# A change to a kernel

A Trainium2 kernel in Tile. Each change is traced through the code before it is run; then its result is given, and at the end why.

## The inputs

From the reference program:

~~~python
kernel_name = 'mk_gnn_preln_d1_gnn_r8_bad59f'
def setup_inputs(seed: int=0):
    np.random.seed(seed)
    _w = jnp.asarray
    def _rec_inputs():
        import jax
        import jax.numpy as jnp
        _gk = jax.random.key(seed)
        x = -0.0003713 + 1 * jax.random.normal(jax.random.fold_in(_gk, 1), (12500, 256), jnp.float32)
        src = jax.random.randint(jax.random.fold_in(_gk, 2), (200000,), 0, 12500, jnp.int32)
        dst = jnp.minimum((12500 * jax.random.uniform(jax.random.fold_in(_gk, 3), (200000,)) ** 2.0).astype(jnp.int32), 99999)
        _o = jnp.argsort(dst, stable=True)
        src = src[_o]
        dst = dst[_o]
        return (x, src, dst)
    x, src, dst = _rec_inputs()
    def _L0_gnn_setup():
        import jax, jax.numpy as jnp
        import numpy as np
        N, HID, HEADS = (6250, 256, 8)
        D = HID // HEADS
        E = 100000
        def _gnn_layer(x, edge_index, Wq, bq, Wk, bk, Wv, bv, Wskip, bskip, gamma, beta):
            n = x.shape[0]
            src, dst = (edge_index[0], edge_index[1])
            q = (x @ Wq + bq).reshape(n, HEADS, D)
            k = (x @ Wk + bk).reshape(n, HEADS, D)
            v = (x @ Wv + bv).reshape(n, HEADS, D)
            logits = jnp.einsum('ehd,ehd->eh', q[dst], k[src]) / jnp.sqrt(jnp.float32(D))
            seg_max = jax.ops.segment_max(logits, dst, num_segments=n)
            expv = jnp.exp(logits - seg_max[dst])
            denom = jax.ops.segment_sum(expv, dst, num_segments=n)
            attn = expv / denom[dst]
            agg = jax.ops.segment_sum(attn[:, :, None] * v[src], dst, num_segments=n)
            out = agg.reshape(n, HID) + (x @ Wskip + bskip)
            h = jax.nn.gelu(out, approximate=False)
            y = x + h
            mu = jnp.mean(y, axis=-1, keepdims=True)
            var = jnp.var(y, axis=-1, keepdims=True)
            return (y - mu) / jnp.sqrt(var + 1e-05) * gamma + beta
        key = jax.random.key(seed)
        ks = jax.random.split(key, 12)
        s = 0.02
        x = jax.random.normal(ks[0], (N, HID), dtype=jnp.float32)
        edge_index = jax.random.randint(ks[1], (2, E), 0, N, dtype=jnp.int64)
        Wq = jax.random.normal(ks[2], (HID, HID), dtype=jnp.float32) * s
        bq = jnp.zeros((HID,), dtype=jnp.float32)
        Wk = jax.random.normal(ks[3], (HID, HID), dtype=jnp.float32) * s
        bk = jnp.zeros((HID,), dtype=jnp.float32)
        Wv = jax.random.normal(ks[4], (HID, HID), dtype=jnp.float32) * s
        bv = jnp.zeros((HID,), dtype=jnp.float32)
        Wskip = jax.random.normal(ks[5], (HID, HID), dtype=jnp.float32) * s
        bskip = jnp.zeros((HID,), dtype=jnp.float32)
        gamma = jnp.ones((HID,), dtype=jnp.float32)
        beta = jnp.zeros((HID,), dtype=jnp.float32)
        return {'x': x, 'edge_index': edge_index, 'Wq': Wq, 'bq': bq, 'Wk': Wk, 'bk': bk, 'Wv': Wv, 'bv': bv, 'Wskip': Wskip, 'bskip': bskip, 'gamma': gamma, 'beta': beta}
    _L0_gnn_all = _L0_gnn_setup()
    _L0_gnn_in = {k: v for k, v in _L0_gnn_all.items() if k in ('Wq', 'bq', 'Wk', 'bk', 'Wv', 'bv', 'Wskip', 'bskip', 'gamma', 'beta')}
    del _L0_gnn_all
    return {'x': x, 'src': src, 'dst': dst, 'L0_gnn_Wq': _L0_gnn_in['Wq'], 'L0_gnn_bq': _L0_gnn_in['bq'], 'L0_gnn_Wk': _L0_gnn_in['Wk'], 'L0_gnn_bk': _L0_gnn_in['bk'], 'L0_gnn_Wv': _L0_gnn_in['Wv'], 'L0_gnn_bv': _L0_gnn_in['bv'], 'L0_gnn_Wskip': _L0_gnn_in['Wskip'], 'L0_gnn_bskip': _L0_gnn_in['bskip'], 'L0_gnn_gamma': _L0_gnn_in['gamma'], 'L0_gnn_beta': _L0_gnn_in['beta']}
~~~

## The kernel

This version passes the check below. Parts that the changes do not touch are left out, as marked.

~~~python
import bisect
import math
from contextlib import ExitStack
import concourse.bass as bass
import concourse.tile as tile
from concourse import mybir
from concourse._compat import with_exitstack
from concourse.bass import ds
from concourse.masks import make_identity
F32 = mybir.dt.float32
BF16 = mybir.dt.bfloat16
I32 = mybir.dt.int32
AF = mybir.ActivationFunctionType
OP = mybir.AluOpType
AX = mybir.AxisListType
# ... lines 16 to 21 left out
P = 128
HEADS = 8
# ... lines 24 to 26 left out
S = 8
K = 3
CH = K * P
# ... lines 30 to 32 left out
USED = {WNN: 30, WN: 60}
# ... lines 34 to 39 left out
ROOM = 128
# ... lines 41 to 43 left out
def gnn_kernel(ctx: ExitStack, tc: tile.TileContext, x, src, dst, Wq, bq, Wk, bk, Wv, bv,
               Wskip, bskip, gamma, beta, out):
    nc = tc.nc
    N, HID = x.shape
    E = src.shape[0]
# ... lines 49 to 56 left out
    dram = ctx.enter_context(tc.tile_pool(name="dram", bufs=1, space=DRAM))
# ... lines 58 to 60 left out
    ident = consts.tile([P, P], F32, name="ident")
# ... lines 62 to 68 left out
    gam = consts.tile([P, HID], F32, name="gam")
# ... lines 70 to 72 left out
    def weights(t, w):
        return nc.sync.dma_start(t, w.rearrange("(c p) n -> p c n", p=P))
    def rows(t, a):
        return nc.scalar.dma_start(t, bass.AP(tensor=a.tensor, offset=a.offset,
                                              ap=[[0, t.shape[0]], [1, HID]]))
    def pieces(b3, b, scale):
        with tc.tile_pool(name="pcs", bufs=1) as pool:
            left = pool.tile([3, 3, HID], F32, name="left")
# ... lines 81 to 105 left out
        ps = psum.tile([P, KC, P], F32, name="ps_t")
# ... lines 107 to 112 left out
        st = pool.tile([P, n, 6], F32, name="st")
# ... lines 114 to 120 left out
    def project(plan, check):
# ... lines 122 to 140 left out
        with tc.tile_pool(name="proj_c", bufs=1) as cpool, \
                tc.tile_pool(name="proj", bufs=2) as pool, \
                tc.tile_pool(name="proj_ps", bufs=2, space=PSUM) as psum:
# ... lines 144 to 163 left out
                    st = pool.tile([P, 4, 6], F32, name="st", bufs=3)
# ... lines 165 to 173 left out
            def spread(g):
                nc.scalar.activation(at[g][3], at[g][1][:, :, 1], AF.Sqrt, bias=eps)
# ... lines 176 to 193 left out
            def turn(i):
                ps = psum.tile([P, KC, P], F32, name="ps_t")
                h = h_of[group[i]][:, i - starts[group[i]], :]
                for c in range(KC):
                    nc.tensor.transpose(ps[:, c, :], h[:, c * P:(c + 1) * P], ident)
                hT = pool.tile([P, KC, P], F32, name="hT", bufs=4)
                nc.scalar.copy(hT, ps)
                return hT
# ... lines 202 to 218 left out
            rooted, waiting, full, ends = [], [], [], [a + n for a, n in zip(starts, sizes)]
            filler, rest = aside(zero, biases), 0
            def stats(g):
                nonlocal measured, summed, counted
                for j in range(starts[g], ends[g]):
                    measure(j)
                for j in range(starts[g], ends[g]):
                    gather_up(j)
                measured = summed = ends[g]
                counted = g + 1
# ... lines 229 to 250 left out
            for i in range(NBLK):
# ... lines 252 to 312 left out
                if rest == 0:
                    rest = next(plan, NBLK)
# ... lines 315 to 319 left out
    def queries(q_tab):
        with tc.tile_pool(name="qry", bufs=2) as pool, \
                tc.tile_pool(name="qry_ps", bufs=2, space=PSUM) as psum:
            for b in range(NBLK):
                h = pool.tile([P, HID], F32, name="h_q")
                nc.sync.dma_start(h, h_tab[b * P:(b + 1) * P, :])
                hT, _ = transposed(pool, psum, h)
# ... lines 327 to 334 left out
    def finish(pool, psum, n, xt, sums, weights, h, b_s, bet, o):
# ... lines 336 to 341 left out
        for b in range(n):
            hT, _ = transposed(pool, psum, h[:, b, :])
# ... lines 344 to 353 left out
        nc.vector.scalar_tensor_tensor(nm, mean, -1.0, rstd, op0=OP.mult, op1=OP.mult)
        for b in range(n):
            nc.scalar.activation(o[:, b, :], o[:, b, :], AF.Identity, scale=rstd[:, b:b + 1],
                                 bias=nm[:, b:b + 1])
        nc.vector.tensor_mul(o, o, gam[:, None, :].to_broadcast([P, n, HID]))
        nc.gpsimd.tensor_add(xt, xt, bet[:, None, :].to_broadcast([P, n, HID]))
        nc.vector.tensor_add(o, o, xt)
# ... lines 361 to 369 stand in the diff
    pl = ctx.enter_context(tc.tile_pool(name="plan", bufs=1))
    flag = pl.tile([1, 3], I32, name="flag")
    idx = pl.tile([P, S, K, NST], I32, name="idx")
    d0_row = pl.tile([1, NST * S], I32, name="d0_row")
    slot_row = pl.tile([1, NSLOT // 2, 4], I32, name="slot_row")
    near = pl.tile([6 * S, S * WN], BF16, name="near")
    near_n = pl.tile([6 * S, 4 * WNN + 4 * WN], BF16, name="near_n")
    e_tab = dram.tile([NST, 6 * S, CH], BF16, name="e_tab")
    pen_tab = dram.tile([NST, 2, S, CH + 1], F32, name="pen_tab")
# ... lines 379 to 385 stand in the diff
    with tc.If(fits > 0) as branch:
        table = dram.tile([S, NT, SUMS], F32, name="table")
        walk_streams(tc, N, HID, NST, KL, many, ident, idx, d0_row, slot_row, near, near_n, e_tab, pen_tab,
                     h_tab, kv_tab, table, x, out, w_q, w_s, one_row, b_q3, b_s3, b_o3,
                     gam, eps)
    with branch.Else():
        gtab = dram.tile([NP + P, SUMS + HEADS], F32, name="gtab")
# ... lines 393 to 395 left out
        with tc.tile_pool(name="gfin", bufs=2) as pool, \
                tc.tile_pool(name="gfin_c", bufs=1) as cpool, \
                tc.tile_pool(name="gfin_ps", bufs=2, space=PSUM) as psum:
# ... lines 399 to 402 left out
            for b0 in range(0, NBLK, NB):
                xt = pool.tile([P, NB, HID], F32, name="x_f")
                sums = pool.tile([P, NB, SUMS], F32, name="sums")
# ... lines 406 to 428 left out
    return bass.AP(tensor=a.tensor, offset=a.offset + first + n - 1, ap=[a.ap[0], [-1, n]])
def fetch_edges(nc, t, a, E, C):
    full, rest = divmod(E, C)
# ... lines 432 to 436 left out
def load_edges(nc, pool, a, E, C, fill, name):
    t = pool.tile([P, C], I32, name=name)
    nc.gpsimd.memset(t, fill)
    fetch_edges(nc, t, a, E, C)
    return t
def load_next(nc, pool, dst, E, C, N):
    nxt = pool.tile([P, 1], I32, name="nxt_i")
    nc.vector.memset(nxt, N)
    starts = E // C if E % C else E // C - 1
# ... lines 446 to 457 stand in the diff
    worst = pool.tile([P, 2], F32, name="worst")
    nc.vector.memset(worst, 0.0)
    zero = ep.tile([1, 1], I32, name="zero_i")
    nc.vector.memset(zero, 0)
    edges = []
    for fill, name in ((N, "edges_i"), (0, "edges_s")):
        edges.append(ep.tile([P, C], I32, name=name))
        nc.gpsimd.memset(edges[-1], fill)
    dst_i, src_i = edges
# ... lines 467 to 473 stand in the diff
                   allow_small_or_imprecise_dtypes=True)
# ... lines 475 to 484 stand in the diff
    nxt_i = load_next(nc, ep, dst, E, C, N)
    fetch_edges(nc, src_i, src, E, C)
    for t in (dst_p, src_p):
        nc.gpsimd.dma_start(t[0:1, :], zero)
    d = ep.tile([P, C + 1], F32, name="chk_d")
    def check():
        nc.scalar.copy(d[:, C:], nxt_i)
# ... lines 492 to 495 left out
        for _ in range(3):
            yield 1
        nc.vector.tensor_reduce(worst[:, 0:1], d[:, :C], AX.X, OP.max)
        for _ in range(3):
            yield 1
    def plan():
        M = slot_row.shape[1] * 2
        due = pool.tile([1, M], I32, name="due")
        nc.gpsimd.iota(due, pattern=[[1, M // 2], [0, 2]], base=0, channel_multiplier=0)
        pad = pool.tile([NST, 1], F32, name="pad")
        nc.gpsimd.memset(pad, PAD)
        for t, a in ((dst_p, dst_i), (src_p, src_i)):
            nc.gpsimd.dma_start(t[1:, 0].rearrange("(p c) -> p c", c=C), a)
# ... lines 509 to 529 stand in the diff
        nc.vector.tensor_copy(at_i, at)
        yield 1
# ... lines 532 to 537 stand in the diff
        def limits(s):
            nc.scalar.activation(past[:, s, :], slot, AF.Relu, scale=-128.0, bias=lim[:, s:s + 1])
        for i in range(2 * S):
            t, tab = ((dch, dst_p), (sch, src_p))[i // S]
            nc.gpsimd.indirect_dma_start(
                out=t[:, i % S, :], out_offset=None, in_=tab[:, :],
                in_offset=bass.IndirectOffsetOnAxis(ap=at_i[:, i % S:i % S + 1], axis=0))
# ... lines 545 to 550 stand in the diff
        d0 = pool.tile([NST, S], F32, name="d0")
        nc.vector.tensor_copy(d0, dch[:, :, 0])
        nc.vector.tensor_copy(d0[0:1, 1:], dch[0:1, 1:, 1])
        nc.vector.memset(d0[0:1, 0:1], 0.0)
        nc.vector.tensor_tensor(d0, d0, last, op=OP.min)
# ... lines 556 to 559 left out
        turn = pool.tile([NST, S], F32, name="turn")
        nc.vector.tensor_copy(turn, dch[:, :, CH - 1])
        nc.vector.tensor_tensor(turn, turn, last, op=OP.min)
# ... lines 563 to 575 left out
        nc.gpsimd.dma_start(d0_row, bass.AP(tensor=d0_d.tensor, offset=d0_d.offset,
                                          ap=[[0, 1], [1, NST * S]]))
# ... lines 578 to 583 left out
        def each(t, a, function, scale, bias):
            for s in range(S):
                nc.scalar.activation(t[:, s], a[:, s], function, scale=scale, bias=bias)
                yield 1
        def row(r):
            return pool.tile([NST, S, CH], BF16, name="row5", bufs=3)
        def stored(r, t):
            nc.gpsimd.dma_start(e_tab[:, r * S:(r + 1) * S, :], t)
# ... lines 592 to 622 left out
        behind = tables()
# ... lines 624 to 638 left out
        line = pool.tile([1, 2, S], F32, name="line")
# ... lines 640 to 644 left out
        bad = pool.tile([1, 3, S], F32, name="bad")
        nc.vector.tensor_sub(bad[:, 0], nn[:, 1:], line[:, 1, :])
        for i, w in enumerate((WNN, WN)):
            nc.vector.tensor_scalar(bad[:, 0, i * 4:i * 4 + 4], bad[:, 0, i * 4:i * 4 + 4],
                                    float(USED[w]), None, op0=OP.is_gt)
        cnt = pool.tile([1, 1, S], F32, name="cnt")
# ... lines 651 to 657 stand in the diff
        done, more_b = done[:, 0], done[:, 1]
        done3 = done.rearrange("o (t s) -> o t s", s=S)
        lead_i = pool.tile([1, S], I32, name="lead_i")
        lead = pool.tile([1, S], F32, name="lead")
        nc.vector.tensor_scalar(lead, cnt[:, 0], float(P - 1), None, op0=OP.add)
# ... lines 663 to 673 left out
        nc.vector.tensor_scalar(full, done, float(P), None, op0=OP.is_ge)
# ... lines 675 to 699 left out
        wide = pool.tile([P, 3, F], F32, name="wide")
        nc.gpsimd.dma_start(wide, bass.AP(tensor=gvu_d.tensor, offset=gvu_d.offset,
                                        ap=[[0, P], [F, 3], [1, F]]))
        num = pool.tile([P, F], F32, name="num")
        nc.gpsimd.iota(num, pattern=[[1, F]], base=0, channel_multiplier=0,
                       allow_small_or_imprecise_dtypes=True)
        k = pool.tile([P, 8], F32, name="k")
        nc.gpsimd.iota(k[:, 0:1], pattern=[[0, 1]], base=0, channel_multiplier=1,
                       allow_small_or_imprecise_dtypes=True)
# ... lines 709 to 734 left out
        ps = psum.tile([1, 3, P], F32, name="ps_w")
# ... lines 736 to 748 left out
        ps = psum.tile([2, P], F32, name="ps_w")
# ... lines 750 to 766 left out
        for _ in behind:
            yield 1
    return plan(), check()
def make_near(tc, near, near_n):
    nc = tc.nc
    wide = S * WN
    with tc.tile_pool(name="near", bufs=1) as pool:
        def iota(t, pattern, base=0):
            nc.gpsimd.iota(t, pattern=pattern, base=base, channel_multiplier=0,
                           allow_small_or_imprecise_dtypes=True)
        pi = pool.tile([6 * S, 2], I32, name="near_p")
        nc.gpsimd.iota(pi, pattern=[[0, 2]], base=0, channel_multiplier=1)
# ... lines 779 to 836 left out
def walk_streams(tc, N, HID, NST, KL, many, ident, idx, d0_row, slot_row, near, near_n, e_tab, pen_tab, h_tab,
                 kv_tab, table, x, out, w_q, w_s, one_row, b_q3, b_s3, b_o3, gam, eps):
    nc = tc.nc
    KV = kv_tab.shape[1]
    SUMS = HID + HEADS
    D = HID // HEADS
    SH = S * HEADS
    KC = HID // P
    NT = table.shape[1]
# ... lines 846 to 848 left out
    def keep(ins):
        before = latest.get(ins.ins.engine)
        if before is not None:
            tc.add_manual_dep(ins.ins, before, mybir.DependencyInfo(
                mybir.DependencyClass.NoSync, mybir.DependencyReason.DATA), reason="kept order")
        latest[ins.ins.engine] = ins.ins.name
        return ins
# ... lines 856 to 859 left out
    class Pair:
# ... lines 861 to 863 left out
        def places(self):
            self.sums = self.pool.tile([P, 2, SUMS], F32, name="sums")
# ... lines 866 to 871 left out
        def fetch(self):
            self.places()
            nodes = loaded(slot_row[0:1, self.m, 0:2], N - P)
            rows = loaded(slot_row[0:1, self.m, 2:4], S * NT - P)
            for b, (node, row) in enumerate(zip(nodes, rows)):
                self.keep(nc.sync.dma_start(self.sums[:, b, :], tab[ds(row, P), :]))
                self.keep(nc.sync.dma_start(self.x[:, b, :], x[ds(node, P), :]))
                self.keep(nc.sync.dma_start(self.h[:, b, :], h_tab[ds(node, P), :]))
        def divisors(self):
            self.den = self.pool.tile([P, 2, HEADS], F32, name="den")
            self.keep(nc.vector.tensor_scalar(self.den, self.sums[:, :, :HEADS], 1e-30, None,
                                              op0=OP.max))
            self.keep(nc.vector.reciprocal(self.den, self.den))
        def turn(self):
            ps = self.ps_h()
            for b in range(2):
                for c in range(KC):
                    self.keep(nc.tensor.transpose(ps[:, b, c, :], self.h[:, b, c * P:(c + 1) * P],
                                                  ident))
            self.hT = self.pool.tile([P, 2, KC, P], F32, name="hT")
            self.keep(nc.scalar.copy(self.hT, ps))
        def divide(self):
            self.keep(nc.vector.tensor_mul(
                self.o.rearrange("p b (h d) -> p b h d", h=HEADS),
                self.sums[:, :, HEADS:].rearrange("p b (h d) -> p b h d", h=HEADS),
                self.den[:, :, :, None].to_broadcast([P, 2, HEADS, D])))
        def skip(self):
            self.ps = self.ps_o()
            self.keep(nc.tensor.matmul(self.ps, one_row, b_s3, start=True, stop=False,
                                       skip_group_check=True))
            for b in range(2):
                for c in range(KC):
                    self.keep(nc.tensor.matmul(self.ps[:, b, :], self.hT[:, b, c, :], w_s[:, c, :],
                                               start=False, stop=False, skip_group_check=True))
        def add(self):
            for b in range(2):
                self.keep(nc.tensor.matmul(self.ps[:, b, :], ident, self.o[:, b, :], start=False,
                                           stop=True, skip_group_check=True))
        def gelu(self):
# ... lines 911 to 920 stand in the diff
            self.rstd = self.pool.tile([P, 2], F32, name="rstd" + self.own, bufs=self.depth)
            self.keep(nc.scalar.activation(self.rstd, self.mv[:, :, 1], AF.Sqrt, bias=eps))
        def factors(self):
            self.nm = self.pool.tile([P, 2], F32, name="nm" + self.own, bufs=self.depth)
            self.keep(nc.vector.reciprocal(self.rstd, self.rstd))
            self.keep(nc.vector.scalar_tensor_tensor(self.nm, self.mv[:, :, 0], -1.0, self.rstd,
                                                     op0=OP.mult, op1=OP.mult))
        def normal(self):
            for b in range(2):
                self.keep(nc.scalar.activation(self.g[:, b, :], self.g[:, b, :], AF.Identity,
                                               scale=self.rstd[:, b:b + 1],
                                               bias=self.nm[:, b:b + 1]))
        def shifted(self):
            self.xb = hot_ps.tile([P, 2, HID], F32, name="ps_hot")
            self.keep(nc.tensor.matmul(self.xb, one_row, b_o3, start=True, stop=False,
                                       skip_group_check=True))
            for b in range(2):
                self.keep(nc.tensor.matmul(self.xb[:, b, :], ident, self.x[:, b, :], start=False,
                                           stop=True, skip_group_check=True))
        def scale(self):
            self.keep(nc.vector.tensor_mul(self.g, self.g,
                                           gam[:, None, :].to_broadcast([P, 2, HID])))
            self.keep(nc.vector.tensor_add(self.y, self.g, self.xb))
        def store(self, b):
            if b == 0 and not self.own:
                self.nodes = loaded(slot_row[0:1, self.m, 0:2], N - P)
            ins = self.keep(nc.sync.dma_start(out[ds(self.nodes[b], P), :], self.y[:, b, :]))
            tc.declare_no_dep(ins.ins, group="stores", reason="a node's row is the same in every block")
            tc.add_to_no_dep_group("stores", ins.ins)
    class Last(Pair):
# ... lines 951 to 954 left out
        def places(self):
# ... lines 956 to 960 left out
            self.o = self.g = self.sums[:, :, HEADS:]
            self.y = self.x
        def fetch_rows(self):
            self.places()
            self.nodes = loaded(slot_row[0:1, self.m, 0:2], N - P)
# ... lines 966 to 971 stand in the diff
            for b, row in enumerate(self.rows):
                self.keep(nc.sync.dma_start(self.sums[:, b, :], tab[ds(row, P), :]))
    rest = []
    with ExitStack() as es:
        def pool_of(name, bufs, **kw):
            return es.enter_context(tc.tile_pool(name=name, bufs=bufs, **kw))
# ... lines 978 to 981 left out
        hot = pool_of("hot", 2)
# ... lines 983 to 997 left out
        def nodes(c):
# ... lines 999 to 1001 left out
        def table_of(function):
            keep(nc.scalar.activation(dummy[:, 1:2], dummy[:, 0:1], function))
        def tiles_of(c):
            return KL if c == NST - 1 else K
        step = [dict() for _ in range(NST + 3)]
        def where(s):
            return (0, NARROW[s], WNN) if s in NARROW else (s // 2 - 1, s % 2 * WN, WN)
# ... lines 1009 to 1018 left out
        def windows(c):
            hw = step[c]["hw"] = hold.tile([P, 3, HID], F32, name="hw")
            for s, node in enumerate(nodes(c)):
                i, at, w = where(s)
# ... lines 1023 to 1049 left out
        def gather(c, j, behind=None):
            t = gath.tile([P, S, KV], F32, name="kv")
            for s in range(S):
# ... lines 1053 to 1055 left out
                if s == 0 and behind:
                    tc.add_manual_dep(ins.ins, behind, mybir.DependencyInfo(
# ... lines 1058 to 1060 left out
        waiting = []
        def gather_row(t, c, j, s, behind):
# ... lines 1063 to 1065 left out
            tc.add_manual_dep(ins.ins, behind, mybir.DependencyInfo(
                mybir.DependencyClass.Sync, mybir.DependencyReason.DATA),
                reason="turn of the gathers")
        def turns(behind, n=1):
            for _ in range(n):
                if waiting:
                    gather_row(*waiting.pop(0), behind)
        def gather_next(c, j):
            if c + 2 < NST and j < tiles_of(c + 2):
                t = gath.tile([P, S, KV], F32, name="kv")
# ... lines 1076 to 1087 left out
        def hot_n(c, j):
            n = near_n.shape[1]
            if j == 0:
                step[c]["to_n"] = hot.tile([P, K, n], F32, name="to_n", bufs=1)
            ps = hot_ps.tile([P, S * WN], F32, name="ps_hot")[:, :n]
            keep(nc.tensor.matmul(ps, step[c]["et"][:, j * P:(j + 1) * P], near_n, start=True,
                                  stop=True))
            turns(latest[PE])
            keep(nc.scalar.activation(step[c]["to_n"][:, j, :], ps, AF.Relu, scale=-1.0,
                                      bias=ones))
# ... lines 1098 to 1108 left out
        def times(c, j, half):
            g = step[c]
            k = g["kv"][j][:, 4 * half:4 * half + 4, :HID].rearrange("p (a b) d -> p a b d", a=2)
            keep(nc.vector.tensor_tensor(k, g["qe", half].rearrange("p b a d -> p a b d"), k,
                                         op=OP.mult))
        def total(c, j):
            g = step[c]
            if j == 0:
                g["L"] = work.tile([P, K, SH], F32, name="L")
            keep(nc.vector.tensor_reduce(g["L"][:, j, :].rearrange("p (s h) -> p s h", s=S),
                                         g["kv"][j][:, :, :HID].rearrange(
                                             "p s (h d) -> p s h d", h=HEADS),
                                         AX.X, OP.add))
# ... lines 1122 to 1125 left out
        def turn(c, j):
            g = step[c]
            g["xt"] = logits
            keep(nc.tensor.transpose(g["xt"][:SH, j * P:(j + 1) * P], g["L"][:, j, :], ident))
            turns(latest[PE])
            if j == 0:
                keep(nc.scalar.copy(g["xt"][:SH, 0:1],
                                    low0 if c == 0 else step[c - 1]["M"][:, CH - 1:]))
        def maxima(c):
            g = step[c]
            n = tiles_of(c) * P
            X, R, pen = g["xt"][:SH, :n], g["xt"][SH:, :n], g["pen"]
# ... lines 1138 to 1144 left out
        def turn_back(c):
            g = step[c]
            for j in range(tiles_of(c)):
                keep(nc.tensor.transpose(weight(j), g["W"][:, j * P:(j + 1) * P],
                                         ident[:SH, :SH]))
            turns(latest[PE])
        def products(c):
            step[c]["vw"] = [work.tile([P, S, SUMS], F32, name="vw", bufs=K) for _ in range(K)]
        def weights(c):
            g = step[c]
            if "vw" not in g:
                products(c)
            keep(nc.scalar.copy(wden[c % 2][0:1], g["kv"][0][0:1, :, HID - HEADS:HID]))
            for j in range(1, tiles_of(c)):
                keep(nc.scalar.copy(g["vw"][j][:, :, :HEADS],
                                    weight(j).rearrange("p (s h) -> p s h", s=S)))
        def weigh(c, j):
# ... lines 1162 to 1170 left out
        def add_up(c, i, tiles=range(K)):
            g = step[c]
            streams = [s for s in range(S) if where(s)[0] == i]
            if tiles[0] == 0:
                g["ps", i] = (hot_ps.tile([P, 2 * HID], F32, name="ps_hot")
                              if i == 1 or i == 2 and c > NST - 3 else
                              ag_ps.tile([P, 2 * HID], F32, name="ps_a"))[:, :SUMS]
            ps = g["ps", i]
            for j in tiles:
                for s in streams:
                    _, at, w = where(s)
                    keep(nc.tensor.matmul(ps[at:at + w, :],
                                          g["to_n"][:, j, i * P + at:i * P + at + w],
                                          g["vw"][j][:, s, :], start=j == 0,
                                          stop=j == tiles_of(c) - 1, skip_group_check=True))
            turns(latest[PE])
            if tiles[-1] < tiles_of(c) - 1:
                return
            if i == 0:
                g["sums"] = work.tile([P, 3, SUMS], F32, name="sums_w", bufs=1)
                g["nodes"] = nodes(c)
            keep(nc.scalar.copy(g["sums"][:, i, :], ps))
            if c + 1 < NST:
                for s in streams:
                    at = where(s)[1]
                    keep(nc.scalar.copy(step[c + 1]["kv"][0][0:1, s, HID - HEADS:],
                                        ps[at:at + 1, :]))
            for s in streams:
                _, at, w = where(s)
                keep(nc.sync.dma_start(table[s, ds(g["nodes"][s], USED[w]), :],
                                       g["sums"][at + 1:at + 1 + USED[w], i, :]))
        due = {}
        for m in range(NPAIR):
            due.setdefault(min(NST, FIN_FIRST + m * FIN_RATE // 32), []).append(m)
        assert all(len(ms) == 1 for c, ms in due.items() if c < NST)
        rest = due.get(NST - 1, []) + due.get(NST, [])
        extra = [m for m in rest if m >= SURE]
        rest = [m for m in rest if m < SURE]
# ... lines 1209 to 1222 left out
        for half in range(2):
# ... lines 1224 to 1242 left out
        assert len(rest) <= 4
        lasts, banks = [], {}
        def room(i):
            if i % 2 == 0:
                room.tile = gath.tile([P, S, KV], F32, name="kv").rearrange("p s d -> p (s d)")
            half = S * KV // 2
            return room.tile[:, i % 2 * half:i % 2 * half + half]
        def bank(i):
            def get():
                if i % 2 == 0:
                    banks[i // 2] = qe_ps.tile([P, 2, 2, HID], F32, name="ps_qe")
                return banks[i // 2][:, i % 2]
            return get
        def last(i):
            if i < len(rest):
                lasts.append(Last(fin, rest[i], room(i),
                                  lambda: hot_ps.tile([P, 2, KC, P], F32, name="ps_hot"),
                                  bank(i), keep))
                lasts[i].fetch_rows()
        pair = before = None
        for c in range(NST - 1):
            pair_next = None
            if c in due:
                pair_next = Pair(fin, due[c][0],
                                 lambda: hot_ps.tile([P, 2, KC, P], F32, name="ps_hot"),
# ... lines 1268 to 1272 left out
            for half in range(2):
                times(c, K - 1, half)
                spread(c + 1, 0, half)
            if before:
                before.factors()
                before.normal()
                before.shifted()
            total(c, K - 1)
            if c:
# ... lines 1282 to 1288 stand in the diff
            turn(c, K - 1)
            if before:
                before.scale()
                before.store(0)
            if c:
                add_up(c - 1, 0, range(K - 1, K))
                add_up(c - 1, 1)
            maxima(c)
            if c:
                add_up(c - 1, 2)
            turn_back(c)
# ... lines 1300 to 1305 stand in the diff
                pair.skip()
            for half in range(2):
                times(c + 1, 0, half)
                spread(c + 1, 1, half)
            total(c + 1, 0)
            weigh(c, 0)
            gather_next(c, 0)
            if pair:
                table_of(AF.Gelu)
                pair.divide()
            if pair_next:
# ... lines 1317 to 1325 stand in the diff
                queries(c + 2, 0)
            if pair:
                pair.gelu()
            turn(c + 1, 0)
            if c + 2 < NST:
                turn_windows(c + 2, 1)
                hot_e(c + 2, 0)
                queries(c + 2, 1)
                for i in range(1, S // 2):
# ... lines 1335 to 1347 stand in the diff
            add_up(c, 0, range(K - 1))
            if c + 2 < NST:
# ... lines 1350 to 1359 stand in the diff
                pair.root()
                table_of(AF.Exp)
# ... lines 1362 to 1445 stand in the diff
            with tc.If(many > 0):
                for m in extra:
                    p = Pair(fin, m, lambda: hot_ps.tile([P, 2, KC, P], F32, name="ps_hot"),
                             lambda: ag_ps.tile([P, 2 * HID], F32, name="ps_a").rearrange(
                                 "p (b d) -> p b d", b=2), lambda ins: ins)
                    for stage in (p.fetch, p.turn, p.skip, p.divisors, p.divide, p.add, p.gelu,
# ... lines 1452 to 1455 left out
def walk_partitions(tc, src, dst, N, NP, HID, ident, flag, q_tab, kv_tab, table, dram):
    nc = tc.nc
    E = src.shape[0]
    KV = kv_tab.shape[1]
    D = HID // HEADS
    SUMS = HID + HEADS
    ROW = SUMS + HEADS
    T = 8
    C = -(-E // (P * T)) * T
    NCHUNK = C // T
    NBLK = NP // P
# ... lines 1467 to 1473 left out
    with tc.tile_pool(name="zero", bufs=1) as pool:
# ... lines 1475 to 1487 left out
    same = edge.tile([P, C], F32, name="same")
    slot = edge.tile([P, C], I32, name="slot")
    label = edge.tile([P, 2], F32, name="label")
    with tc.tile_pool(name="prep", bufs=1) as pool:
# ... lines 1492 to 1498 left out
        nc.gpsimd.iota(own, pattern=[[0, 1]], base=NP, channel_multiplier=1,
                       allow_small_or_imprecise_dtypes=True)
# ... lines 1501 to 1513 left out
    small = walk.enter_context(tc.tile_pool(name="small", bufs=3))
# ... lines 1515 to 1529 left out
    for c in range(NCHUNK):
# ... lines 1531 to 1533 left out
        X = small.tile([P, HEADS, T + 1], F32, name="X")
# ... lines 1535 to 1546 left out
        R = small.tile([P, HEADS, T + 1], F32, name="R")
# ... lines 1548 to 1582 left out
    with tc.tile_pool(name="mrg", bufs=1) as pool, \
            tc.tile_pool(name="mrg_ps", bufs=1, space=PSUM) as psum:
        firsts = pool.tile([P, ROW], F32, name="firsts")
        ld = nc.sync.dma_start(firsts, table[NP:, :])
        for s in scatters[-6 * T:]:
            tc.add_manual_dep(ld.ins, s.ins.name,
# ... lines 1589 to 1593 left out
        ps = psum.tile([P, 2, P], F32, name="ps_lab")
# ... lines 1595 to 1603 left out
        wide = pool.tile([P, HEADS, P], F32, name="wide")
# ... lines 1605 to 1623 left out
        step = pool.tile([P, P], F32, name="step")
        nc.gpsimd.iota(step, pattern=[[-1, P]], base=0, channel_multiplier=1,
                       allow_small_or_imprecise_dtypes=True)
# ... lines 1627 to 1629 left out
        before = pool.tile([P, 2, P], F32, name="before")
# ... lines 1631 to 1634 left out
        where = pool.tile([P, 2], F32, name="where")
        nc.vector.scalar_tensor_tensor(where, prior, float(OFF), label, op0=OP.mult, op1=OP.add)
# ... lines 1637 to 1650 left out
def sort_edges(tc, src_i, dst_i, sorted_d, ident, nblk):
    nc = tc.nc
    C = dst_i.shape[1]
    with tc.tile_pool(name="srt", bufs=1) as one, tc.tile_pool(name="srt2", bufs=2) as two, \
            tc.tile_pool(name="srt_ps", bufs=1, space=PSUM) as psum:
        lane = one.tile([P, P], F32, name="lane")
        nc.gpsimd.iota(lane, pattern=[[1, P]], base=0, channel_multiplier=0,
                       allow_small_or_imprecise_dtypes=True)
        step = one.tile([P, P], F32, name="s_step")
        nc.gpsimd.iota(step, pattern=[[1, P]], base=0, channel_multiplier=-1,
                       allow_small_or_imprecise_dtypes=True)
        above = one.tile([P, P], F32, name="above")
        below = one.tile([P, P], F32, name="below")
        nc.vector.tensor_scalar(above, step, 0.0, None, op0=OP.is_gt)
        nc.vector.tensor_scalar(below, step, 0.0, None, op0=OP.is_lt)
# ... lines 1666 to 1676 left out
        base = one.tile([P, nblk], F32, name="base")
# ... lines 1678 to 1694 left out
        nc.tensor.matmul(ps_a, above, base, start=True, stop=True)
        nc.tensor.matmul(ps_b, ones, base, start=True, stop=True)
# ... lines 1697 to 1720 left out
            at = two.tile([P, 1], I32, name="at")
            nc.vector.tensor_add(at, pos[:, 0:1], pos[:, 1:2])
            nc.vector.tensor_add(base, base, ps)
            pair = two.tile([P, 2], I32, name="pair")
# ... lines 1725 to 1754 left out
~~~

## The check

Each version is built for the chip and then run in the instruction-level simulator with its race detector on. The run must end, and the outputs must be finite and agree with the reference within bounds. A version can fail by a data race, a semaphore race, a deadlock, NaN or inf, wrong values, a read of memory that it has not written, or a refusal by the build. The simulator fills memory that was never written with NaN and refuses most reads of bytes that still belong to an earlier tile. Tile gives a tile its slot at its first write; tiles of one tag take their slots in the order in which the code first writes them, while other ready work may be reordered; a deadlock over slots is found when the kernel is built.

## Change 1, to the kernel above

~~~diff
--- before.py
+++ after.py
@@ -361,9 +361,9 @@
     LEN = -(-E // S)
     NST = -(-(LEN + LEN // 128) // (CH - 1))
     KL = next(n for n in range(1, K + 1)
-              if (NST - 1) * (CH - 1) + n * P - 1 - LEN >= min(ROOM, NST * (CH - 1) - LEN))
-    assert KL > 1
-    SLACK = (NST - 1) * (CH - 1) + KL * P - 1 - LEN
+              if S * ((NST - 1) * (CH - 1) + n * P - 1) - E >= ROOM)
+    assert KL == 1
+    HOLDS = (NST - 1) * (CH - 1) + KL * P - 1
     NT = NP + P
     NSLOT = (NBLK + S - 1) // 2 * 2
     assert NSLOT <= P
@@ -379,7 +379,7 @@
     with tc.tile_pool(name="pln", bufs=1) as pool, tc.tile_pool(name="pln_e", bufs=1) as ep, \
             tc.tile_pool(name="pln_ps", bufs=1, space=PSUM) as psum:
         with tc.manual_schedule():
-            project(*make_plan(tc, pool, ep, psum, src, dst, N, LEN, NST, SLACK, NT, dram, ident,
+            project(*make_plan(tc, pool, ep, psum, src, dst, N, HOLDS, NST, NT, dram, ident,
                                flag, idx, d0_row, slot_row, e_tab, pen_tab))
     fits = nc.values_load(flag[0:1, 0:1], min_val=0, max_val=1)
     many = nc.values_load(flag[0:1, 2:3], min_val=0, max_val=1)
@@ -446,12 +446,13 @@
     nc.gpsimd.dma_start(nxt[:starts], bass.AP(tensor=dst.tensor, offset=dst.offset + C,
                                               ap=[[C, starts], [1, 1]]))
     return nxt
-def make_plan(tc, pool, ep, psum, src, dst, N, LEN, NST, SLACK, NT, dram, ident, flag, idx, d0_row,
+def make_plan(tc, pool, ep, psum, src, dst, N, HOLDS, NST, NT, dram, ident, flag, idx, d0_row,
               slot_row, e_tab, pen_tab):
     nc = tc.nc
     E = src.shape[0]
     STEP = CH - 1
-    C = -(-max(E, (S - 1) * LEN + SLACK + STEP * NST + 1) // P)
+    SPARE = S * HOLDS - E
+    C = -(-max(E, (S - 1) * HOLDS + STEP * NST + 1) // P)
     dst_p = dram.tile([1 + P * C, 1], I32, name="dst_p")
     src_p = dram.tile([1 + P * C, 1], I32, name="src_p")
     d0_d = dram.tile([NST, S], I32, name="d0_d")
@@ -467,7 +468,7 @@
     ones = pool.tile([NST, S, CH], BF16, name="row_ones")
     nc.gpsimd.memset(ones, 1.0)
     begin = pool.tile([NST, S + 1], F32, name="begin")
-    nc.gpsimd.iota(begin[:, :S], pattern=[[LEN, S]], base=0, channel_multiplier=0,
+    nc.gpsimd.iota(begin[:, :S], pattern=[[HOLDS, S]], base=-SPARE - 1, channel_multiplier=0,
                    allow_small_or_imprecise_dtypes=True)
     step = pool.tile([NST, 1], F32, name="step")
     nc.gpsimd.iota(step, pattern=[[0, 1]], base=0, channel_multiplier=STEP,
@@ -475,10 +476,13 @@
     slot = pool.tile([NST, CH], F32, name="slot_n")
     nc.gpsimd.iota(slot, pattern=[[1, CH]], base=0, channel_multiplier=0,
                    allow_small_or_imprecise_dtypes=True)
-    hd = ep.tile([NST, S - 1, SLACK + 1], I32, name="hd")
+    nth = pool.tile([NST, SPARE + 1], F32, name="nth")
+    nc.gpsimd.iota(nth, pattern=[[1, SPARE + 1]], base=1, channel_multiplier=0,
+                   allow_small_or_imprecise_dtypes=True)
+    hd = ep.tile([NST, S - 1, SPARE + 2], I32, name="hd")
     ld = ep.tile([NST, 1], I32, name="ld")
-    nc.gpsimd.dma_start(hd, bass.AP(tensor=dst.tensor, offset=dst.offset + LEN - 1,
-                                  ap=[[0, NST], [LEN, S - 1], [1, SLACK + 1]]))
+    nc.gpsimd.dma_start(hd, bass.AP(tensor=dst.tensor, offset=dst.offset + HOLDS - SPARE - 1,
+                                  ap=[[0, NST], [HOLDS, S - 1], [1, SPARE + 2]]))
     nc.gpsimd.dma_start(ld, bass.AP(tensor=dst.tensor, offset=dst.offset + E - 1,
                                   ap=[[0, NST], [1, 1]]))
     fetch_edges(nc, dst_i, dst, E, C)
@@ -509,21 +513,27 @@
         for r in (3, 4):
             nc.gpsimd.dma_start(e_tab[:, r * S:(r + 1) * S, :], ones)
         yield LANDED
-        hf = ep.tile([NST, S - 1, SLACK + 1], F32, name="hf")
+        hf = ep.tile([NST, S - 1, SPARE + 2], F32, name="hf")
         for a in (0, 4):
             nc.scalar.copy(hf[:, a:min(a + 4, S - 1)], hd[:, a:min(a + 4, S - 1)])
             yield 1
-        last = pool.tile([NST, S], F32, name="last")
-        nc.vector.tensor_copy(last[:, :S - 1], hf[:, :, 0])
-        nc.vector.tensor_copy(last[:, S - 1:], ld)
-        nc.vector.tensor_tensor(hf[:, :, 1:], hf[:, :, 1:],
-                                hf[:, :, 0:1].to_broadcast([NST, S - 1, SLACK]), op=OP.is_equal)
-        yield 2
-        more = pool.tile([NST, S - 1], F32, name="more")
-        nc.vector.tensor_reduce(more, hf[:, :, 1:], AX.X, OP.add)
-        yield 2
+        mark = pool.tile([NST, S - 1, SPARE + 1], F32, name="mark", tag="wide")
+        fit = pool.tile([NST, S - 1, SPARE + 1], F32, name="fit", tag="row5", bufs=3)
+        top = pool.tile([NST, S], F32, name="top")
+        nc.vector.memset(top[:, 0:1], float(SPARE + 1))
+        nc.vector.tensor_tensor(mark, hf[:, :, 1:], hf[:, :, :SPARE + 1], op=OP.not_equal)
+        yield 1
+        nc.vector.tensor_tensor(mark, mark, nth[:, None, :].to_broadcast([NST, S - 1, SPARE + 1]),
+                                op=OP.mult)
+        yield 1
+        for s in range(1, S):
+            nc.vector.scalar_tensor_tensor(fit[:, s - 1], mark[:, s - 1], top[:, s - 1:s],
+                                           mark[:, s - 1], op0=OP.is_le, op1=OP.mult)
+            nc.vector.tensor_reduce(top[:, s:s + 1], fit[:, s - 1], AX.X, OP.max)
+            if s % 3 == 0:
+                yield 1
         nc.vector.memset(begin[:, S:], float(E))
-        nc.vector.tensor_add(begin[:, 1:S], begin[:, 1:S], more)
+        nc.vector.tensor_add(begin[:, :S], begin[:, :S], top)
         at = pool.tile([NST, S], F32, name="at_f")
         nc.vector.tensor_scalar(at, begin[:, :S], step, None, op0=OP.add)
         at_i = pool.tile([NST, S], I32, name="at_i")
@@ -532,6 +542,19 @@
         lim = pool.tile([NST, S], F32, name="lim")
         nc.vector.tensor_sub(lim, begin[:, 1:], at)
         nc.vector.tensor_scalar(lim, lim, 128.0, 128.0, op0=OP.mult, op1=OP.add)
+        last = pool.tile([NST, S], F32, name="last")
+        def ends():
+            for s in range(1, S):
+                nc.vector.scalar_tensor_tensor(fit[:, s - 1], mark[:, s - 1], top[:, s:s + 1],
+                                               hf[:, s - 1, :SPARE + 1], op0=OP.is_equal,
+                                               op1=OP.mult)
+                if s % 4 == 3:
+                    yield
+            yield
+            nc.vector.tensor_reduce(last[:, :S - 1], fit, AX.X, OP.add)
+            nc.vector.tensor_copy(last[:, S - 1:], ld)
+            yield
+        behind = ends()
         dch = pool.tile([NST, S, CH], I32, name="dch", tag="dch")
         sch = pool.tile([NST, S, CH], I32, name="sch", tag="sch")
         past = pool.tile([NST, S, CH], BF16, name="past")
@@ -545,6 +568,7 @@
             if i % 2:
                 if i > 2:
                     limits(i // 2 - 1)
+                    next(behind, None)
                 yield -1
         limits(S - 1)
         yield -GATHERED
@@ -651,7 +675,7 @@
         nc.vector.tensor_sub(cnt[:, 0], nn[:, 1:], nn[:, :S])
         nc.vector.tensor_scalar(bad[:, 1], cnt[:, 0], float(P), None, op0=OP.is_lt)
         nc.vector.memset(bad[:, 2], 0.0)
-        nc.vector.tensor_scalar(bad[:, 2, :S - 1], more[0:1, :], float(SLACK), None, op0=OP.is_ge)
+        nc.vector.tensor_scalar(bad[:, 2, :S - 1], top[0:1, 1:], 1.0, None, op0=OP.is_lt)
         yield from spend(2)
         F = NST * S
         done = ep.tile([1, 2, F], F32, name="done2", tag="chk_d")
@@ -911,10 +935,12 @@
             self.keep(nc.scalar.activation(self.g, self.ps, AF.Gelu))
         def stats(self):
             self.keep(nc.vector.tensor_add(self.g, self.g, self.h))
+            self.measured(self.g)
+        def measured(self, g):
             st = self.pool.tile([P, 2, 6], F32, name="st")
             self.mv = self.pool.tile([P, 2, 2], F32, name="mv" + self.own, bufs=self.depth)
             for b in range(2):
-                self.keep(nc.vector.bn_stats(st[:, b, :], self.g[:, b, :]))
+                self.keep(nc.vector.bn_stats(st[:, b, :], g[:, b, :]))
             for b in range(2):
                 self.keep(nc.vector.bn_aggr(self.mv[:, b, :], st[:, b, :]))
         def root(self):
@@ -966,6 +992,15 @@
             for b, node in enumerate(self.nodes):
                 self.keep(nc.sync.dma_start(self.x[:, b, :], x[ds(node, P), :]))
                 self.keep(nc.sync.dma_start(self.h[:, b, :], h_tab[ds(node, P), :]))
+        def more(self):
+            self.keep(nc.gpsimd.tensor_add(self.g, self.g, self.h))
+        def measure(self):
+            self.measured(self.g)
+        def graded(self):
+            self.keep(nc.gpsimd.tensor_mul(self.g, self.g,
+                                           gam[:, None, :].to_broadcast([P, 2, HID])))
+        def lifted(self):
+            self.keep(nc.vector.tensor_add(self.y, self.g, self.xb))
         def find_sums(self):
             self.rows = loaded(slot_row[0:1, self.m, 2:4], S * NT - P)
         def fetch_sums(self):
@@ -1282,7 +1317,7 @@
                 weigh(c - 1, K - 1)
                 gather_next(c - 1, K - 1)
             if c == NST - 2:
-                for i in range(2):
+                for i in range(len(rest)):
                     last(i)
             if c + 2 < NST:
                 turn_windows(c + 2, 0)
@@ -1300,6 +1335,8 @@
             for j in range(K):
                 hot_n(c, j)
             weights(c)
+            if c == NST - 2:
+                break
             if pair:
                 pair.turn()
                 pair.divisors()
@@ -1317,9 +1354,6 @@
                 pair_next.fetch()
             if before:
                 before.store(1)
-            if c == NST - 2:
-                for i in range(2, 4):
-                    last(i)
             if pair:
                 pair.add()
             if c + 2 < NST:
@@ -1335,13 +1369,8 @@
                     hot_e(c + 2, i)
             for half in range(2):
                 times(c + 1, 1, half)
-                if tiles_of(c + 1) == K:
-                    spread(c + 1, K - 1, half)
+                spread(c + 1, K - 1, half)
             total(c + 1, 1)
-            if c == NST - 2:
-                for p in lasts[:2]:
-                    p.turn()
-                    p.skip()
             weigh(c, 1)
             gather_next(c, 1)
             turn(c + 1, 1)
@@ -1350,10 +1379,6 @@
                 penalties(c + 2)
             if c + 3 < NST:
                 prefetch(c + 3)
-            if c == NST - 2:
-                weigh(c, K - 1)
-                older, pair, before = pair, pair_next, None
-                break
             if pair:
                 table_of(AF.Sqrt)
                 pair.stats()
@@ -1362,84 +1387,96 @@
             before, pair = pair, pair_next
             if c > 1:
                 step[c - 2] = None
-        c = NST - 1
-        n = tiles_of(c)
-        table_of(AF.Exp)
-        if n == K:
-            for half in range(2):
-                times(c, K - 1, half)
-            total(c, K - 1)
-            turn(c, K - 1)
-        add_up(c - 1, 0, range(K - 1, K))
-        maxima(c)
-        add_up(c - 1, 1)
-        turn_back(c)
-        add_up(c - 1, 2)
-        for j in range(n):
-            hot_n(c, j)
-        products(c)
-        for j in range(1, n):
-            weigh(c, j)
-        weights(c)
+        a, c = NST - 2, NST - 1
+        older, pair = pair, pair_next
+        pairs = [p for p in (older, pair) if p]
+        if older:
+            older.turn()
+            older.divisors()
+            older.skip()
+        if pair:
+            pair.fetch()
+        if before:
+            before.store(1)
+        if older:
+            table_of(AF.Gelu)
+            older.divide()
+            older.add()
+            older.gelu()
+        for half in range(2):
+            times(c, 0, half)
+        total(c, 0)
+        for p in lasts[:2]:
+            p.turn()
+            p.skip()
+        weigh(a, 0)
+        turn(c, 0)
+        hot_n(c, 0)
         if pair:
             pair.turn()
             pair.skip()
             pair.divisors()
             pair.divide()
-        weigh(c, 0)
-        table_of(AF.Gelu)
-        if pair:
             pair.add()
             pair.gelu()
-        if older:
-            older.stats()
+        table_of(AF.Exp)
+        maxima(c)
+        weigh(a, 1)
+        for i in range(2):
+            add_up(a, i, range(K - 1))
+        turn_back(c)
+        weigh(a, 2)
+        for i in range(2):
+            add_up(a, i, range(K - 1, K))
+        add_up(a, 2)
+        products(c)
+        weights(c)
+        weigh(c, 0)
+        for p in pairs:
+            p.stats()
+        table_of(AF.Sqrt)
+        for p in pairs:
+            p.root()
         for p in lasts:
             p.find_sums()
-        for i in range(3):
-            add_up(c, i, range(n))
-        for p in lasts:
-            p.fetch_sums()
-        if pair:
-            pair.stats()
-        table_of(AF.Sqrt)
-        for p in (older, pair):
-            if p:
-                p.root()
         for p in lasts[2:3]:
             p.turn()
             p.skip()
-        for p in (older, pair):
-            if p:
-                p.factors()
-                p.normal()
-        for p in (older, pair):
-            if p:
-                p.shifted()
-        table_of(AF.Gelu)
+        for i in range(3):
+            add_up(c, i, range(1))
+        for p in lasts:
+            p.fetch_sums()
+        for p in pairs:
+            p.factors()
+            p.normal()
         for p in lasts[3:]:
             p.turn()
             p.skip()
-        for p in (older, pair):
-            if p:
-                p.scale()
-                p.store(0)
-                p.store(1)
+        for p in pairs:
+            p.shifted()
+        table_of(AF.Gelu)
+        for p in pairs:
+            p.scale()
+            p.store(0)
+            p.store(1)
         for p in lasts:
             p.divisors()
             p.divide()
             p.add()
             p.gelu()
+            p.more()
         table_of(AF.Sqrt)
         for i in range(len(lasts) + 2):
             if i < len(lasts):
-                lasts[i].stats()
+                lasts[i].measure()
                 lasts[i].root()
             if 0 < i <= len(lasts):
                 lasts[i - 1].factors()
                 lasts[i - 1].normal()
+                lasts[i - 1].graded()
                 lasts[i - 1].shifted()
             if i > 1:
-                lasts[i - 2].scale()
+                lasts[i - 2].lifted()
                 lasts[i - 2].store(0)
                 lasts[i - 2].store(1)
         if extra:
~~~

### Trace

1. Hunks in order.
 - Constants: new `KL` rule, `HOLDS` for `SLACK`.
 - `make_plan`: signature, `SPARE`, `C`, `begin`, `nth`, `hd`.
 - `plan`: `mark` (tag "wide"), `fit` (tag "row5"), `top`, `last` through the generator `ends()`, `next(behind, None)`, and the `bad[:, 2]` test.
 - `Pair`: `stats` is split. `Last`: `more`, `measure`, `graded`, `lifted`.
 - Walk: all `last(i)` calls come at once (kv slots of `gath`), the loop breaks right after `weights(c)` at `c == NST - 2`, the `spread` guard goes, and the tail is rewritten (`to_n`, `vw`, `ps_hot`, `ps_a`, weights, logits).

2. Constants. E = 200000, S = 8, LEN = 25000, CH = 384. NST = ceil(25195/383) = 66. For n = 1, 8·(24895+127) − 200000 = 176, at least 128, so KL = 1 and the assert holds. HOLDS = 25022, SPARE = 176. C = ceil(max(200000, 175154+25278+1)/128) = ceil(200433/128) = 1566, as with the old formula (200429).

3. Are the stream starts right? `begin[s]` = 25022s − 177 + top[s], and top[0] = 177 gives 0. `hd[s-1, k]` is dst at 25022s − 177 + k. `mark[k]` is k+1 where element k+1 differs from k, so the start lands on a new node. `is_le` keeps top falling, so no stream exceeds 25022 edges; the last has at most 200000 − 174978 = 25022. The largest read of `hd` is index 175154, inside dst. The largest gather start is 175154 + 24895 = 200049, and 384 elements end at 200433, below 1 + 128·1566 = 200449.

4. Is `last` complete before `d0` reads it? `ends()` yields after s = 3, after s = 7, after the loop, and after the reduce. `next` runs for i = 3, 5, ..., 15, seven times, and the fourth performs the reduce and the copy from `ld`. `is_equal` with top picks `hf` at k = top−1, the dst just before the boundary. A top of 0 is flagged by `is_lt 1.0`, which takes the other branch. The name `behind` is reassigned only later. This hunk gives the right values.

5. Tags. `mark` and `fit` are 7·177·4 = 4956 bytes. `wide` is 3·528·4 = 6336 and a row5 tile is 8·384·2 = 6144, so the slots do not grow. The printed `wide` and the rows come after the last `next` that reads `mark` and `fit`. Every `fit[:, s-1]` is written before the full reduce. The yields replaced (2+2) equal those added (1+1+2). `hd` and `hf` grow by 756 bytes each and `nth` adds 708; the total cannot be formed from the printed lines.

6. kv slots. Each steady iteration has six kv tiles live before `weigh(c-1, K-1)`. At c = 64, after that weigh, live are three of step 64 and one of step 65, since `gather_next(63, j)` now fetches only j = 0. `room` adds two, giving six. The early `last(i)` calls therefore need no more than the steady state does.

7. New engine operands. `more` and `graded` run on gpsimd over `self.g`, `self.h` and `gam`. `self.g` for `Last` is `sums[:, :, HEADS:]`, a slice of a `gath` kv tile in SBUF, and `h` is filled by DMA. `lifted` on the vector engine reads one PSUM operand, `xb`. All are legal by the Trainium skill's PSUM page, where GpSimd alone may not touch PSUM.

8. Tail, the carried row. `add_up(a, i)` writes row 0, columns 248 to 511, of `step[65]["kv"][0]`. `total(c, 0)` has read the K columns by then, and `weights(c)` and `weigh(c, 0)` come after `add_up(a, 2)`. That order is sound. `turn_back(c)` now stands before `weigh(a, 2)`, but with one tile it writes only `weight(0)`; the body of `weigh` is left out.

9. Tail, `to_n`. Is its slot free when `hot_n(c, 0)` stands before every `add_up(a, ...)`? The allocation is `step[c]["to_n"] = hot.tile([P, K, n], F32, name="to_n", bufs=1)`, one slot. In steady iterations `hot_n(c, 0)` follows `add_up(c - 1, 2)`, the last reader of the previous tile. For c = 64, `hot_n(64, 0..2)` fills `to_n` of step 64 before the break. Its readers are the matmuls `g["to_n"][:, j, i * P + at:...]` in `add_up(64, i)` for i = 0, 1, 2.

10. The new tail emits, in order, `weigh(a, 0)`, `turn(c, 0)`, `hot_n(c, 0)`, the pair stages, `maxima(c)`, `weigh(a, 1)`, `add_up(a, i, range(K - 1))`, `turn_back(c)`, `weigh(a, 2)`, and the remaining `add_up(a, ...)`. `hot_n(65, 0)` makes a second `to_n` tile. Its first write is `nc.scalar.activation(step[c]["to_n"][:, j, :], ps, AF.Relu, ...)`, which needs the only slot, held by step 64's tile until `add_up(64, 2)` has read it.

11. Could the scheduler simply put that activation later? It is wrapped in `keep`, which adds a dependency from each kept instruction to the previous kept one on that engine. Everything kept on ScalarE after it must follow it. That includes `pair.turn`'s `nc.scalar.copy(self.hT, ps)`, whose result feeds `pair.skip`'s kept matmuls, which precede `add_up(64, ...)` in TensorE's chain.

12. Without a pair, does the cycle open? `add_up(a, 0)` has `keep(nc.scalar.copy(g["sums"][:, 0, :], ps))` on ScalarE, also chained behind the blocked activation. The release needs only the matmuls, so that copy alone does not close a cycle. `turn_back(c)` stands on TensorE before the remaining `add_up` matmuls and reads `g["W"]` of `maxima(c)`; `table_of(AF.Exp)` just before suggests a ScalarE exponential there, though those lines are left out. With the pair the cycle is visible in printed lines: Relu waits for the slot, the slot for `add_up(64)`, `add_up(64)` for `pair.skip` in order, `pair.skip` for `hT`, and `hT` for the Relu.

13. The rest of the tail. `products(c)` only makes the `vw` tiles, and a slot is taken at a first write, which here comes after `add_up(a, 2)`, the last reader of step 64's `vw` tiles. `pairs` are stored after `scale`, and `lasts` after `lifted`. Nothing there is met earlier.

14. Weighing. The plan hunks and the kv slots hold. The single-slot `to_n` is requested for step 65 ahead of all the readers of step 64's tile, with kept order on both engines. That is a circular wait over a slot on every schedule, which should be found when the kernel is built. The forecast is a deadlock.

Verdict before the run: it deadlocks (chance of passing: 4 in 100).

### Result

The version deadlocked.

~~~text
DeadlockException: Deadlock detected!
Tile to_n_23743 (needed by I-23746, InstActivation from kernel.py::1131) is waiting for a slot of tag 'to_n' (without tag= or offset=, a tile's tag is its name) of pool 'hot' (bufs=1); all of that tag's slots are held by to_n_23652.
If the tiles on a line above must be live at the same time, raise bufs= for their tag or give some of them another tag.
  line 1788, in kernel: with _tile.TileContext(nc) as tc:
~~~

## Trying a fix

Steps 9 to 12 found this: `to_n_23743`, needed by `I-23746`, is step 65's tile from the early `hot_n(c, 0)`; `to_n_23652` is likely step 64's, still awaiting `add_up(a, ...)`. The write must follow `add_up(a, 2)`; moving it needs no second buffer.

~~~diff
--- before.py
+++ after.py
@@ -1412,5 +1412,4 @@
         weigh(a, 0)
         turn(c, 0)
-        hot_n(c, 0)
         if pair:
             pair.turn()
@@ -1430,4 +1429,5 @@
             add_up(a, i, range(K - 1, K))
         add_up(a, 2)
+        hot_n(c, 0)
         products(c)
         weights(c)
~~~

`hot_n(c, 0)` now follows every reader of step 64's `to_n` and still precedes `add_up(c, i, range(1))`, so the single slot rotates without a cycle. No tile or byte is added, and its `ps_hot` request comes after the copies out of both earlier sums. The risk is a second fault in left-out bodies, such as `weigh`, `weight` or the room for `nth`, `hd` and `hf`. That risk is moderate, so a pass is likelier than not. Chance of passing: 77 in 100.

The patched version passed the check.

The pass confirms that the new place of `hot_n(c, 0)` breaks the slot cycle, and shows no second fault behind it; the patched version was not run on a chip. The patch cures the fault. Through `keep` it also puts the Relu behind the copies out of step 64's sums, and its matmul behind those of `add_up(a, ...)`; the slot alone does not ask for that, but the steady loop has the same order. It gives up the chance of filling step 65's tile ahead of step 64's sums. `bufs=2` on `to_n` is another place to mend, if the space allows, which no run tested.

## Why change 1 failed

A tile of a one-slot tag cannot be written before the last use of the tile that holds the slot. Here `bufs=1` makes the slot of `to_n` the only one, and `keep` holds the blocked write in its place on ScalarE, so all that is kept behind it waits too. A deadlock follows where a reader of step 64's tile needs, directly or through other instructions, something behind that write. In the kernel before change 1, `add_up(c - 1, 2)` stood before `hot_n(c, j)`, so the slot was free in program order.

On a chip. The build stops while the instructions are being ordered, so no program exists and nothing reaches a chip.

The trace in hindsight. The forecast was right, for the real cause. Steps 9 to 11 decided it: one slot, `hot_n(c, 0)` ahead of the `add_up(a, ...)` readers, and kept order. Recounting gives the same 66, 25022, 176, 1566, 200433, 4956, 756 and 708. Step 7 is false in "GpSimd alone may not touch PSUM": the Trainium skill's PSUM page bars DMA as well; the verdict does not depend on it. Step 11 rests on left-out lines for `pair`'s keep function, and step 12 also for the body of `maxima`, so step 12 is false where it says that with the pair the cycle is visible in printed lines. Step 14's "on every schedule" rests on the same left-out lines. The runs settle that the slot cycle existed and that moving one call removes it; they do not show which link closed it, with or without `pair`. The plan hunks and the early `last(i)` calls ran as part of the patched version, which passed; no run tested them alone.

To carry over. When a step that fills a tile is moved earlier among kept-order instructions, find the last use of the tile that holds its slot, which with `bufs=1` is the previous tile of that tag. If any use of that tile now stands after the new tile's first write in the code, the move is safe only if that use needs nothing, directly or through other instructions, that is ordered behind the write.
